# A change to a kernel

A Trainium2 kernel in Tile. Each change is traced through the code before it is run; then its result is given, and at the end why.

## The inputs

The reference program's inputs, by name, type and shape:

~~~text
x: float32 [4, 512, 512]
ctx_2048: float32 [4, 1024, 512]
mask_BxS2_bf1: bool [4, 1024]
L0_attn_wq_comp: float32 [512, 128]
L0_attn_wq_up: float32 [128, 2048]
L0_attn_wk: float32 [512, 128]
L0_attn_wv: float32 [512, 128]
L0_attn_q_norm_w: float32 [128]
L0_attn_k_norm_w: float32 [128]
L0_attn_sink_logit: float32 [16]
L0_attn_out_w1: float32 [4, 512, 512]
L0_attn_out_w2: float32 [2048, 512]
L0_xattn_Wq: float32 [512, 512]
L0_xattn_Wk: float32 [512, 128]
L0_xattn_Wv: float32 [512, 128]
L0_xattn_Wo: float32 [512, 512]
L0_ffn_w_gate: float32 [2048, 512]
L0_ffn_w_up: float32 [2048, 512]
L0_ffn_w_down: float32 [512, 2048]
~~~

## The kernel

This version passes the check below. Parts that the changes do not touch are left out, as marked.

~~~python
import math
from contextlib import ExitStack
import numpy as np
import concourse.bass as bass
import concourse.tile as tile
from concourse import mybir
from concourse.bass import ts
from concourse.masks import make_identity
from concourse._compat import with_exitstack
F32 = mybir.dt.float32
F32R = mybir.dt.float32r
BF16 = mybir.dt.bfloat16
U32 = mybir.dt.uint32
U8 = mybir.dt.uint8
AF = mybir.ActivationFunctionType
ALU = mybir.AluOpType
AX = mybir.AxisListType
PSUM = bass.MemoryType.PSUM
P = 128
B, T, D = 4, 512, 512
NT = B * T // P
QT = T // P
DC = D // P
G = 4
HG = 4
HEADS = G * HG
KEYS = 1024
KT = KEYS // P
DH = 32
FF = 2048
FC = FF // P
LN_EPS = 1e-5
RMS_EPS = 1e-6
Q_EPS = 1e-5
NEG = -1e30
FAR = -(2.0 ** 100)
MAGIC = 12582912.0
HAD_SCALE = float(np.float32(1.0 / np.sqrt(FF)))
R_POS, R_OFF, R_TOP = 3 * DH, 3 * DH + 2, 3 * DH + 3
# ... lines 40 to 47 left out
):
    nc = tc.nc
    const = ctx.enter_context(tc.tile_pool(name="const", bufs=1))
    resid = ctx.enter_context(tc.tile_pool(name="resid", bufs=1))
    small = ctx.enter_context(tc.tile_pool(name="small", bufs=4))
    xres = resid.tile([P, NT, D], F32, name="xres")
    for t in range(QT):
        nc.sync.dma_start(out=xres[:, t, :], in_=x[0, ts(t, P)])
    ident = const.tile([P, P], F32, name="ident")
    make_identity(nc, ident)
    ident_b = const.tile([P, P], BF16, name="ident_b")
    nc.vector.tensor_copy(ident_b, ident)
    neghalf = const.tile([P, QT], F32, name="neghalf")
    nc.gpsimd.memset(neghalf, -0.5)
    least = const.tile([P, 2, QT], F32, name="least")
    nc.gpsimd.memset(least[:, 0], LN_EPS)
    nc.gpsimd.memset(least[:, 1], Q_EPS)
    def power_neg_half(dst, src):
        nc.gpsimd.tensor_tensor(dst, src, neghalf[:, :src.shape[1]], ALU.pow)
    def row_stats(t0, n):
        stats = small.tile([P, QT, 6], F32, name="stats", bufs=2)
        mv = small.tile([P, QT, 2], F32, name="mv")
        for i in range(n):
            nc.vector.bn_stats(stats[:, i, :], xres[:, t0 + i, :])
            nc.vector.bn_aggr(mv[:, i, :], stats[:, i, :])
        return mv
    def layernorm_stats(t0, n):
        mv = row_stats(t0, n)
        veps = small.tile([P, QT], F32, name="veps")
        rstd = small.tile([P, QT], F32, name="rstd")
        nc.vector.tensor_scalar(veps[:, :n], mv[:, :n, 1], LN_EPS, None, ALU.add)
        power_neg_half(rstd[:, :n], veps[:, :n])
        return mv, rstd
    def norm_of(t0, n):
        mv = row_stats(t0, n)
        veps, rstd, shift = (
            small.tile([P, QT], F32, name=name, bufs=1) for name in ("veps2", "rstd2", "shift")
# ... lines 85 to 93 left out
    def norm_rows(dst, t, i, rstd, shift):
        nc.scalar.activation(
            dst, xres[:, t, :], AF.Identity, bias=shift[:, i:i + 1], scale=rstd[:, i:i + 1]
        )
    def normalize(dst, t, i, mv, rstd):
        nc.vector.tensor_scalar(
            dst, xres[:, t, :], mv[:, i, 0:1], rstd[:, i:i + 1], ALU.subtract, ALU.mult
        )
    def transpose_rows(pool, src, dst, tag="tr", copy=None):
        ps = pool.tile([P, DC, P], F32, tag=tag, name="tr_ps")
        for c in range(DC):
            nc.tensor.transpose(ps[:, c, :], src[:, ts(c, P)], ident)
        (copy or nc.scalar.copy)(dst, ps)
    dram = ctx.enter_context(tc.tile_pool(name="dram", bufs=1, space=bass.MemoryType.DRAM))
    ternary = {
        "g": dram.tile([P, DC, FF], BF16, name="tern_g"),
        "u": dram.tile([P, DC, FF], BF16, name="tern_u"),
        "d": dram.tile([P, FC, D], BF16, name="tern_d"),
    }
    steps = const.tile([P, 3], F32, name="steps")
    magic = const.tile([P, 3], F32, name="magic")
    for i, value in enumerate((MAGIC, MAGIC + 127.0, 127.0)):
        nc.gpsimd.memset(magic[:, i:i + 1], value)
    xw = ctx.enter_context(tc.tile_pool(name="xw", bufs=1))
    cxp = ctx.enter_context(tc.tile_pool(name="cxp", bufs=2))
    wk_sb = xw.tile([P, DC, P], F32, name="wk_sb")
    wv_sb = xw.tile([P, DC, P], F32, name="wv_sb")
    wq_sb = xw.tile([P, HG, DC, P], F32, name="wq_sb")
    wo_sb = xw.tile([P, HG, D], F32, name="wo_sb")
    ones32 = xw.tile([P, DH], F32, name="ones32")
    nc.gpsimd.memset(ones32, 1.0)
    some_all = xw.tile([P, B], F32, name="some_all")
    key_rows = dram.tile([B, 2, KEYS], F32R, name="key_rows")
    query_rows = dram.tile([HG, 3, G, T], F32R, name="query_rows")
# ... lines 128 to 142 left out
    bank, values_pool = {}, {}
    def some_bank(shape, name):
        return bank["pool"].tile(shape, F32, tag=bank["tag"], name=name)
    def move(out, in_, by=None):
        (by or nc.sync).dma_start(out=out.bitcast(F32), in_=in_.bitcast(F32))
    def transpose4(src, dst, copy):
        ps = some_bank([P, DC, P], "tr_ps")
        for c in range(DC):
            nc.tensor.transpose(ps[:, c, :], src[:, ts(c, P)], ident)
        copy(dst, ps)
    class KeysValues:
        def __init__(self, b):
            self.b, self.cxT, self.kH = b, {}, {}
            self.kL = bx.tile([P, KEYS], F32R, name="kL", bufs=2)
            self.cx = self.load(0)
        def load(self, quarter):
            cxs = []
            for i in range(2):
                cx = cxp.tile([P, D], F32, name="cx")
                at = (2 * quarter + i) * P
                nc.sync.dma_start(out=cx, in_=context[self.b, at:at + P])
                cxs.append(cx)
            return cxs
        def turn(self, quarter):
            self.cxT[quarter] = bx.tile([P, DC, 2 * P], F32, name="cxT", bufs=2)
            for i, cx in enumerate(self.cx):
                transpose4(
                    cx, self.cxT[quarter][:, :, ts(i, P)],
                    nc.vector.tensor_copy if i % 2 else nc.scalar.copy,
                )
            if quarter < 3:
                self.cx = self.load(quarter + 1)
        def keys(self, quarter):
# ... lines 176 to 182 left out
            if quarter % 2 == 0:
                self.kH[half] = bx.tile([P, T], F32R, tag="t", name="kH", bufs=3)
# ... lines 185 to 190 left out
        def send(self, half, by=None):
            ks, at = kss[self.b % 2], ts(half, T)
            for r, src in ((0, self.kH[half]), (2 * DH, self.kH[half]), (DH, self.kL[:, at])):
                for g in range(G):
                    move(ks[r:r + DH, g, at], src[g * DH:(g + 1) * DH, :], by)
        def rows(self):
            ks = kss[self.b % 2]
            for r, n, of in ((R_POS, 2, 0), (R_OFF, 1, 1)):
                for i in range(n):
                    move(
                        ks[r + i:r + i + 1, :, :],
                        key_rows[self.b:self.b + 1, of].unsqueeze(1).to_broadcast([1, G, KEYS]),
                        nc.gpsimd,
                    )
        def values(self, quarter):
            if quarter == 0:
                self.va = values_pool["bp"].tile([P, KT, P], F32, name="va", bufs=2)
            v_ps = some_bank([P, 2, P], "v_ps")
            for i in range(2):
                for c in range(DC):
                    nc.tensor.matmul(
                        v_ps[:, i, :], lhsT=self.cxT[quarter][:, c, ts(i, P)], rhs=wv_sb[:, c, :],
                        start=(c == 0), stop=(c == DC - 1),
                    )
            nc.scalar.copy(self.va[:, 2 * quarter:2 * quarter + 2, :], v_ps)
    def rows_of(b):
        hT = bx.tile([P, DC, T], F32, name="h2T")
# ... lines 218 to 220 left out
        for i in range(QT + 1):
            if i < QT:
                h = bx.tile([P, D], F32, name="h2", bufs=2)
# ... lines 224 to 228 left out
    def queries(m, half):
        b, hh = divmod(m, HG)
        if half == 0:
            qHs[m] = bx.tile([P, T], F32R, tag="t", name="qH", bufs=3)
            qLs[m] = bx.tile([P, T], F32R, name="qL", bufs=3)
        qH, qL, at = qHs[m], qLs[m], ts(half, 2 * P)
# ... lines 235 to 244 left out
    def send_queries(m, by=None):
        qs = qss[m % HG]
        for r, src in ((0, qHs[m]), (DH, qHs[m]), (2 * DH, qLs[m])):
            for g in range(G):
                move(qs[r:r + DH, g, :], src[g * DH:(g + 1) * DH, :], by)
    def scale_of(amax, factor):
        inv = small.tile([P, QT], F32, tag="qinv", name="qinv")[:, :amax.shape[1]]
        nc.vector.reciprocal(inv, amax)
        nc.vector.tensor_scalar(inv, inv, 128.0 * factor, None, ALU.mult)
        return inv
    def quantize(dst, src, inv):
        nc.scalar.activation(src, src, AF.Identity, bias=magic[:, 0:1], scale=inv)
        nc.scalar.activation(dst, src, AF.Relu, bias=magic[:, 1:2], scale=-1.0)
    def take_back(dst, src):
        nc.scalar.activation(dst, src, AF.Identity, bias=magic[:, 2:3], scale=-1.0)
    xqTs, sgus = {}, {}
    sgu_all = const.tile([P, 2, NT], F32, name="sgu_all")
    def ffn_rows(t0, n, pool, tags, bufs, places):
        rstd, shift = norm_of(t0, n)
        yield
        h = pool.tile([P, n, D], F32, tag=tags[0], name="h3", bufs=bufs[0])
# ... lines 266 to 268 left out
        peaks = small.tile([P, 2, QT], F32, name="peaks", bufs=1)
        nc.scalar.copy(peaks[:, 1], least[:, 1])
        for i in range(n):
            nc.vector.tensor_reduce(
                peaks[:, 0, i:i + 1], h[:, i, :], AX.X, ALU.max, apply_absolute_value=True
            )
        amax, inv = (small.tile([P, QT], F32, name=name, bufs=1) for name in ("amax1", "inv1"))
# ... lines 276 to 284 left out
        xq = pool.tile([P, n, D], BF16, tag=tags[1], name="xq", bufs=bufs[1])
# ... lines 286 to 290 left out
        for i0 in range(0, n, 2):
            yield
            ps = bank["pool"].tile([P, 2, DC, P], BF16, tag=bank["tag"], name="xq_ps")
            for i in range(2):
                for c in range(DC):
                    nc.tensor.transpose(ps[:, i, c, :], xq[:, i0 + i, ts(c, P)], ident_b)
            to = places(i0)
            take_back(to, ps)
            for i in range(2):
                xqTs[t0 + i0 + i] = to[:, i]
    def butterfly(src, dst, n):
        a, o = (
            z.rearrange("p (n two s) i -> p n two (s i)", two=2, s=1 << n) for z in (src, dst)
        )
        nc.vector.tensor_tensor(o[:, :, 0, :], a[:, :, 0, :], a[:, :, 1, :], ALU.add)
        nc.vector.tensor_tensor(o[:, :, 1, :], a[:, :, 0, :], a[:, :, 1, :], ALU.subtract)
    class Tile:
        def __init__(self, t):
            self.t, self.u_ps, self.sl = t, {}, {}
        def gated_mm(self, n):
            if n == 0:
                self.mid = bw.tile([P, FC, P], F32, tag="qs3", name="mid")
            g_ps = gup.tile([P, 512], F32, tag="gu", name="g_ps")
            u_ps = gup.tile([P, 512], F32, tag="gu", name="u_ps")
            for acc, w in ((g_ps, wT["g"]), (u_ps, wT["u"])):
                for c in range(DC):
                    nc.tensor.matmul(
                        acc, lhsT=xqTs[self.t][:, c, :], rhs=w[c][:, ts(n, 512)],
                        start=(c == 0), stop=(c == DC - 1),
                    )
            self.u_ps[n], self.sl[n] = u_ps, cxp.tile([P, 512], F32, tag="cx", name="sl")
            nc.scalar.activation(self.sl[n], g_ps, AF.Silu, scale=sgus[self.t][:, 0:1])
        def gated_mul(self, n):
            u_ps, sl = self.u_ps[n], self.sl[n]
            nc.vector.scalar_tensor_tensor(
                self.mid[:, 4 * n:4 * n + 4, :], u_ps.rearrange("p (f i) -> p f i", i=P),
                sgus[self.t][:, 1:2], sl.rearrange("p (f i) -> p f i", i=P), ALU.mult, ALU.mult
            )
        def first(self, half):
            if half == 0:
                self.mix = bw.tile([P, FC, P], F32, tag="qs2", name="mix")
            butterfly(self.mid[:, ts(half, 8), :], self.mix[:, ts(half, 8), :], 0)
        def turn(self, q):
            if q == 0:
                self.mT = {}
            self.mT[q] = c2.tile([P, 4, P], F32, name="mT")
            transpose_rows(
                ctr, self.mix[:, 4 * q:4 * q + 4, :].rearrange("p f i -> p (f i)"), self.mT[q]
            )
        def inner(self, q):
            if q == 0:
                self.y = [
                    c1.tile([P, FC, P], F32, name=f"y{i}", bufs=2) for i in range(2)
                ]
            y_ps = cmm.tile([P, 4, P], F32, tag="mm", name="y_ps")
            for k in range(4):
                nc.tensor.matmul(
                    y_ps[:, k, :], lhsT=self.mT[q][:, k, :], rhs=had, start=True, stop=True
                )
            nc.scalar.copy(self.y[0][:, 4 * q:4 * q + 4, :], y_ps)
        def outer(self, n):
            butterfly(self.y[(n + 1) % 2], self.y[n % 2], n)
        def peak(self):
            self.yf = self.y[1].rearrange("p f i -> p (f i)")
            amax = small.tile([P, 1], F32, tag="amax2", name="amax2")
            nc.vector.tensor_reduce(amax, self.yf, AX.X, ALU.max, apply_absolute_value=True)
            nc.vector.tensor_scalar(amax, amax, HAD_SCALE, Q_EPS, ALU.mult, ALU.max)
            inv = scale_of(amax, HAD_SCALE)
            self.sd = small.tile([P, 1], F32, tag="sd", name="sd")
            nc.vector.tensor_tensor(self.sd, steps[:, 2:3], amax, ALU.mult)
            self.inv2 = inv
        def by_vector(self, half):
            return self.t == NT - 1 and half == 1
        def quantize(self, half):
            if half == 0:
                self.yq = c2.tile([P, FF], BF16, name="yq")
                self.yqT = c2.tile([P, FC, P], BF16, name="yqT")
            at = ts(half, FF // 2)
            yq, yf = self.yq[:, at], self.yf[:, at]
            if self.by_vector(half):
                nc.vector.tensor_scalar(yf, yf, self.inv2, MAGIC, ALU.mult, ALU.add)
                nc.vector.tensor_scalar(yq, yf, MAGIC + 127.0, MAGIC, ALU.min, ALU.subtract)
            else:
                quantize(yq, yf, self.inv2)
        def back(self, q):
            ps = cmm.tile([P, 8, P], BF16, tag="mm", name="yq_ps")
            for k in range(8):
                nc.tensor.transpose(ps[:, k, :], self.yq[:, ts(8 * q + k, P)], ident_b)
            if self.by_vector(q):
                nc.vector.tensor_copy(self.yqT[:, 8 * q:8 * q + 8, :], ps)
            else:
                take_back(self.yqT[:, 8 * q:8 * q + 8, :], ps)
        def down(self):
            self.d_ps = cdp.tile([P, D], F32, name="d_ps") if self.t != NT - 2 else \
                gup.tile([P, D], F32, tag="gu", name="d_ps")
            for f in range(FC):
                nc.tensor.matmul(
                    self.d_ps, lhsT=self.yqT[:, f, :], rhs=wT["d"][f],
                    start=(f == 0), stop=(f == FC - 1),
                )
        def result(self):
            res = c2.tile([P, D], F32, name="res")
            nc.vector.scalar_tensor_tensor(
                res, self.d_ps, self.sd, xres[:, self.t, :], ALU.mult, ALU.add
            )
            b, i = divmod(self.t, QT)
            nc.sync.dma_start(out=out[b, i * P:(i + 1) * P, :], in_=res)
    with tc.tile_pool(name="aw", bufs=1) as aw, tc.tile_pool(name="akv", bufs=2) as akv, \
            tc.tile_pool(name="a2", bufs=2) as a2, \
            tc.tile_pool(name="aq", bufs=1, space=PSUM) as qp, \
            tc.tile_pool(name="asc", bufs=1, space=PSUM) as scp, \
            tc.tile_pool(name="af", bufs=2, space=PSUM) as fp:
        early, late = ExitStack(), ExitStack()
        ap = early.enter_context(tc.tile_pool(name="ap", bufs=2, side="right"))
        wqc_sb = aw.tile([P, DC, P], F32, name="wqc_sb")
        nc.sync.dma_start(out=wqc_sb, in_=wq_comp.rearrange("(c p) n -> p c n", p=P))
        wkv_sb = aw.tile([P, DC, 2 * P], F32, name="wkv_sb")
        nc.sync.dma_start(out=wkv_sb[:, :, 0:P], in_=wk.rearrange("(c p) n -> p c n", p=P))
        nc.sync.dma_start(out=wkv_sb[:, :, P:2 * P], in_=wv.rearrange("(c p) n -> p c n", p=P))
        cos_sb = aw.tile([P, QT, 64], F32, name="cos_sb")
        nc.sync.dma_start(out=cos_sb, in_=c_cos.rearrange("(t p) n -> p t n", p=P))
        sin_sb = aw.tile([P, QT, 64], F32, name="sin_sb")
        nc.sync.dma_start(out=sin_sb, in_=c_sin.rearrange("(t p) n -> p t n", p=P))
        kq_col = aw.tile([P, 2], F32, name="kq_col")
        nc.sync.dma_start(out=kq_col[:, 0:1], in_=k_norm_w.rearrange("(p o) -> p o", o=1))
        nc.sync.dma_start(out=kq_col[:, 1:2], in_=q_norm_w.rearrange("(p o) -> p o", o=1))
        kw_col = aw.tile([P, 1], F32, name="kw_col")
        nc.vector.scalar_tensor_tensor(
            kw_col, kq_col[:, 0:1], 1.0 / math.sqrt(P), kq_col[:, 1:2], ALU.mult, ALU.mult
        )
        wqu_sb = aw.tile([P, HEADS * P], F32, name="wqu_sb")
        nc.sync.dma_start(out=wqu_sb, in_=wq_up)
        sink_sb = aw.tile([P, HEADS], F32, name="sink_sb")
        nc.sync.dma_start(out=sink_sb, in_=sink.partition_broadcast(P))
        nsink_sb = aw.tile([P, HEADS], F32, name="nsink_sb")
        nc.vector.tensor_scalar(nsink_sb, sink_sb, -1.0, None, ALU.mult)
        older = aw.tile([P, P], F32, name="older")
        nc.gpsimd.memset(older, 0.0)
        nc.gpsimd.affine_select(
            out=older, in_=older, compare_op=ALU.is_ge, fill=1.0, base=0,
            pattern=[[-1, P]], channel_multiplier=1,
        )
        older_t = aw.tile([P, P], F32, name="older_t")
        nc.gpsimd.memset(older_t, 1.0)
        nc.gpsimd.affine_select(
            out=older_t, in_=older_t, compare_op=ALU.is_gt, fill=0.0, base=0,
            pattern=[[-1, P]], channel_multiplier=1,
        )
        newer_t = aw.tile([P, P], F32, name="newer_t")
        nc.gpsimd.memset(newer_t, 0.0)
        nc.gpsimd.affine_select(
            out=newer_t, in_=newer_t, compare_op=ALU.is_gt, fill=1.0, base=0,
            pattern=[[-1, P]], channel_multiplier=1,
        )
        neg_sb = aw.tile([P, P], F32, name="neg_sb")
        nc.gpsimd.memset(neg_sb, NEG)
        def heads(ap):
            return ap.unsqueeze(1).to_broadcast([P, HG, P])
        def of_tile(t, qt):
            return lambda lo, hi: t[:, qt, lo:hi].unsqueeze(1).to_broadcast([P, HG, hi - lo])
        def of_tiles(t, i0, n):
            return lambda lo, hi: t[:, i0:i0 + n, lo:hi]
        def rope(dst, src, n, cos, sin):
            sq = a2.tile([P, n, P], F32, tag="sq", name="sq", bufs=1)
            nc.scalar.activation(sq, src, AF.Square)
            nc.scalar.copy(dst[:, :, 64:P], src[:, :, 64:P])
            ra = a2.tile([P, n, 64], F32, tag="ra", name="ra", bufs=1)
            rb = a2.tile([P, n, 64], F32, tag="rb", name="rb", bufs=1)
            nc.vector.tensor_tensor(ra, src[:, :, 0:64], cos(0, 64), ALU.mult)
            nc.vector.tensor_tensor(rb[:, :, 0:32], src[:, :, 32:64], sin(0, 32), ALU.mult)
            nc.vector.tensor_tensor(rb[:, :, 32:64], src[:, :, 0:32], sin(32, 64), ALU.mult)
            nc.vector.tensor_tensor(dst[:, :, 0:64], ra, rb, ALU.add)
            ss = small.tile([P, HG], F32, tag="ss", name="ss")
            nc.vector.tensor_reduce(ss[:, :n], sq, AX.X, ALU.add)
            nc.vector.tensor_scalar(ss[:, :n], ss[:, :n], 1.0 / P, RMS_EPS, ALU.mult, ALU.add)
            rs = small.tile([P, HG], F32, tag="rs", name="rs")
            power_neg_half(rs[:, :n], ss[:, :n])
            return rs
        made = {}
        def before(b):
            hT = ap.tile([P, DC, T], F32, name="hT", bufs=1)
            at_once = 1 if b == 0 else QT
            for i in range(QT):
                if i % at_once == 0:
                    mv, rstd = layernorm_stats(b * QT + i, at_once)
                h = ap.tile([P, D], F32, name="h", bufs=1) if b else a2.tile([P, D], F32, tag="q", name="h")
                normalize(h, b * QT + i, i % at_once, mv, rstd)
                if b:
                    yield
                transpose_rows(fp, h, hT[:, :, ts(i, P)], tag="f")
                if b == 0:
                    yield
            qc_ps = fp.tile([P, T], F32, tag="f", name="qc_ps")
            for c in range(DC):
                nc.tensor.matmul(
                    qc_ps, lhsT=wqc_sb[:, c, :], rhs=hT[:, c, :], start=(c == 0), stop=(c == DC - 1)
                )
                if c == 1:
                    yield
            qcT = akv.tile([P, T], F32, name="qcT")
            nc.scalar.copy(qcT, qc_ps)
            yield
            v = akv.tile([P, QT, P], F32, name="v")
            kn = ap.tile([P, QT, P], F32, name="kn", bufs=1)
            for i0 in (0, 2):
                kv_ps = fp.tile([P, 2, 2 * P], F32, tag="f", name="kv_ps")
                for i in range(2):
                    for c in range(DC):
                        nc.tensor.matmul(
                            kv_ps[:, i, :], lhsT=hT[:, c, ts(i0 + i, P)], rhs=wkv_sb[:, c, :],
                            start=(c == 0), stop=(c == DC - 1),
                        )
                    if i == 0:
                        yield
                nc.scalar.copy(v[:, i0:i0 + 2, :], kv_ps[:, :, P:2 * P])
                rs = rope(
                    kn[:, i0:i0 + 2, :], kv_ps[:, :, 0:P], 2,
                    of_tiles(cos_sb, i0, 2), of_tiles(sin_sb, i0, 2),
                )
                nc.gpsimd.tensor_tensor(
                    kn[:, i0:i0 + 2, :], kn[:, i0:i0 + 2, :],
                    rs[:, :2].unsqueeze(2).to_broadcast([P, 2, P]), ALU.mult,
                )
                yield
            ktr = fp.tile([P, QT, P], F32, tag="f", name="ktr")
            for i in range(QT):
                nc.tensor.transpose(ktr[:, i, :], kn[:, i, :], ident)
            kT = akv.tile([P, T], F32, name="kT")
            nc.vector.tensor_scalar(
                kT, ktr.rearrange("p t k -> p (t k)"), kw_col, None, ALU.mult
            )
            made[b] = qcT, kT, v
            yield
        wf = aw.tile([P, HEADS, D], F32, name="wf")
        def fold():
            w2s = {}
            def turned(n):
                g, h = divmod(n, HG)
                if h == 0:
                    w2s[g] = ap.tile([P, DC, D], F32, name="w2")
                    nc.sync.dma_start(
                        out=w2s[g], in_=out_w2[g * D:(g + 1) * D].rearrange("(c p) o -> p c o", p=P)
                    )
                w1 = ap.tile([P, D], F32, name="w1")
                nc.sync.dma_start(out=w1, in_=out_w1[g, ts(h, P)])
                w1T = ap.tile([P, DC, P], F32, name="w1T")
                transpose_rows(fp, w1, w1T, tag="y", copy=nc.vector.tensor_copy)
                return w1T
            w1T = turned(0)
            yield
            for n in range(HEADS):
                after = turned(n + 1) if n + 1 < HEADS else None
                f_ps = fp.tile([P, D], F32, tag="y", name="f_ps")
                for c in range(DC):
                    nc.tensor.matmul(
                        f_ps, lhsT=w1T[:, c, :], rhs=w2s[n // HG][:, c, :],
                        start=(c == 0), stop=(c == DC - 1),
                    )
                    yield
                nc.scalar.copy(wf[:, n, :], f_ps)
                w1T = after
        def project(t, attnT):
            y = fp.tile([P, D], F32, tag="y", name="y")
            for h in range(HEADS):
                nc.tensor.matmul(
                    y, lhsT=attnT[:, h, :], rhs=wf[:, h, :], start=(h == 0), stop=(h == HEADS - 1)
                )
                yield
            nc.vector.tensor_tensor(xres[:, t, :], y, xres[:, t, :], ALU.add)
        def ternary_weights():
            ones = aw.tile([P, 1], F32, name="ones")
            nc.gpsimd.memset(ones, 1.0)
            invs = aw.tile([P, 3], F32, name="invs")
            def chunk(n, k):
                raw = ap.tile([P, 4, 512], F32, tag="w2", name="raw")
                w = (w_gate, w_up, w_down)[n]
                of = w[:, ts(k, 512)] if n == 2 else w[ts(k, 512)]
                nc.sync.dma_start(out=raw, in_=of.rearrange("(r p) n -> p r n", p=P))
                return raw
            for n in range(3):
                part = small.tile([P, 8], F32, tag="part", name="part", bufs=1)
                for k in range(4):
                    raw = chunk(n, k)
                    for h in range(2):
                        nc.vector.tensor_reduce(
                            part[:, 2 * k + h:2 * k + h + 1], raw[:, 2 * h:2 * h + 2, :], AX.XY, ALU.add,
                            apply_absolute_value=True,
                        )
                    yield
                tot_ps = fp.tile([P, 8], F32, tag="f", name="tot_ps")
                nc.tensor.matmul(
                    tot_ps, lhsT=ones.to_broadcast([P, P]), rhs=part, start=True, stop=True
                )
                mean = small.tile([P, 1], F32, tag="mean", name="mean", bufs=1)
                nc.vector.tensor_reduce(mean, tot_ps, AX.X, ALU.add)
                nc.vector.tensor_scalar(mean, mean, 1.0 / (FF * D), Q_EPS, ALU.mult, ALU.max)
                nc.vector.tensor_scalar(steps[:, n:n + 1], mean, 1.0 / 128.0, None, ALU.mult)
                nc.vector.reciprocal(invs[:, n:n + 1], mean)
            def half_chunk(n, k, h):
                raw = ap.tile([P, 2, 512], F32, tag="w2", name="raw")
                w = (w_gate, w_up, w_down)[n]
                of = w[h * 2 * P:(h + 1) * 2 * P, ts(k, 512)] if n == 2 else \
                    w[k * 512 + h * 2 * P:k * 512 + (h + 1) * 2 * P]
                nc.scalar.dma_start(out=raw, in_=of.rearrange("(r p) n -> p r n", p=P))
                return raw
            for n, dst in enumerate(ternary.values()):
                for k in range(4):
                    tern = ap.tile([P, 4, 512], BF16, name="tern", bufs=1)
                    for h in range(2):
                        r = half_chunk(n, k, h)
                        nc.vector.tensor_scalar(r, r, invs[:, n:n + 1], -1.0, ALU.mult, ALU.max)
                        nc.vector.tensor_scalar(r, r, 1.0, MAGIC, ALU.min, ALU.add)
                        nc.vector.tensor_scalar(
                            tern[:, 2 * h:2 * h + 2, :], r, MAGIC, None, ALU.subtract
                        )
                        yield
                    for c0 in (0, 2):
                        st = ap.tile([P, 2, 512], BF16, tag="w1", name="wst")
                        for r in range(4):
                            nc.sync.dma_start_transpose(
                                out=st[:, :, ts(r, P)], in_=tern[:, r, ts(c0 // 2, 2 * P)]
                            )
                        to = dst[:, 4 * k + c0:4 * k + c0 + 2, :] if n == 2 else \
                            dst[:, c0:c0 + 2, ts(k, 512)]
                        nc.sync.dma_start(out=to, in_=st)
                    yield
        def mask_rows():
            rows = ap.tile([B, 2, KEYS], F32R, tag="hT", name="rows", bufs=1)
            both = rows.bitcast(F32)
            mask_u8 = ap.tile([B, KEYS], U8, tag="h", name="mask_u8", bufs=1)
# ... lines 621 to 623 left out
            some = small.tile([B, 1], F32, name="some", bufs=1)
            nc.vector.tensor_copy(both[:, 1], mask_u8)
            nc.vector.tensor_reduce(some, both[:, 1], AX.X, ALU.max)
            nc.vector.tensor_scalar(both[:, 1], both[:, 1], 1.0, -FAR, ALU.subtract, ALU.mult)
            nc.vector.tensor_scalar(rows, both, some, None, ALU.mult)
            yield
            move(key_rows, rows)
            rows = ap.tile([HG * 3, G, T], F32R, tag="hT", name="rows", bufs=1)
# ... lines 632 to 634 left out
            yield
            nc.gpsimd.tensor_copy(rows, rows.bitcast(F32))
            yield
            move(query_rows.rearrange("h r g t -> (h r) g t"), rows)
            some_ps = fp.tile([P, B], F32, tag="f", name="some_ps")
            nc.tensor.matmul(
                some_ps, lhsT=some.to_broadcast([B, P]), rhs=ident[:B, :B], start=True, stop=True
            )
            nc.vector.tensor_copy(some_all, some_ps)
            yield
        class Unit:
            def __init__(self, n):
                self.t, self.g = divmod(n, G)
                self.b, self.qt = divmod(self.t, QT)
            def queries(self):
                q_ps = qp.tile([P, HG, P], F32, tag="q", name="q_ps")
                nc.tensor.matmul(
                    q_ps, lhsT=made[self.b][0][:, ts(self.qt, P)], rhs=wqu_sb[:, ts(self.g, HG * P)],
                    start=True, stop=True,
                )
                self.q = a2.tile([P, HG, P], F32, name="q")
                self.rs = rope(self.q, q_ps, HG, of_tile(cos_sb, self.qt), of_tile(sin_sb, self.qt))
            def turn(self):
                tr = qp.tile([P, HG, P], F32, tag="q", name="qtr")
                for h in range(HG):
                    nc.tensor.transpose(tr[:, h, :], self.q[:, h, :], ident)
                self.qT = a2.tile([P, HG, P], F32, name="qT", bufs=1)
                nc.scalar.copy(self.qT, tr)
            def scores(self):
                g, qt, kT = self.g, self.qt, made[self.b][1]
                sc = scp.tile([P, HG, 2 * P], F32, name="sc")
                first = 1 if qt == 0 else 0
                for h in range(HG):
                    nc.tensor.matmul(
                        sc[:, h, first * P:], lhsT=self.qT[:, h, :],
                        rhs=kT[:, (qt - 1 + first) * P:(qt + 1) * P], start=True, stop=True,
                    )
                s = a2.tile([P, HG, P], F32, name="s")
                nc.scalar.copy(s, sc[:, :, P:2 * P])
                nc.vector.copy_predicated(
                    s, heads(older.bitcast(U32)), heads(neg_sb) if qt == 0 else sc[:, :, 0:P]
                )
                nm = small.tile([P, HG], F32, tag="nm", name="nm")
                nc.vector.tensor_reduce(nm, s, AX.X, ALU.max, negate=True)
                nc.vector.tensor_tensor(nm, nm, self.rs, ALU.mult)
                nc.vector.tensor_tensor(nm, nm, nsink_sb[:, ts(g, HG)], ALU.min)
                es = small.tile([P, HG], F32, tag="es", name="es")
                nc.vector.tensor_tensor(es, nm, sink_sb[:, ts(g, HG)], ALU.add)
                self.s, self.nm, self.es = s, nm, es
            def weights(self):
                s, nm, es = self.s, self.nm, self.es
                self.p = a2.tile([P, HG, P], F32, name="p")
                den = small.tile([P, HG], F32, tag="den", name="den")
# ... lines 688 to 692 left out
                nc.scalar.activation(es, es, AF.Exp)
                nc.vector.tensor_tensor(den, den, es, ALU.add)
                nc.vector.reciprocal(den, den)
                nc.gpsimd.tensor_tensor(
                    self.p, self.p, den.unsqueeze(2).to_broadcast([P, HG, P]), ALU.mult
                )
            def turn_weights(self):
                ptr = qp.tile([P, HG, P], F32, tag="p", name="ptr")
                for h in range(HG):
                    nc.tensor.transpose(ptr[:, h, :], self.p[:, h, :], ident)
                self.pT = a2.tile([P, 2, HG, P], F32, name="pT", bufs=1)
                nc.vector.tensor_tensor(self.pT[:, 1], ptr, heads(newer_t), ALU.mult)
                if self.qt > 0:
                    nc.vector.tensor_tensor(self.pT[:, 0], ptr, heads(older_t), ALU.mult)
            def values(self):
                v, qt = made[self.b][2], self.qt
                av = qp.tile([P, HG, P], F32, tag="p", name="av")
                nc.tensor.matmul(av, lhsT=v[:, qt, :], rhs=self.pT[:, 1], start=True, stop=(qt == 0))
                if qt > 0:
                    nc.tensor.matmul(
                        av, lhsT=v[:, qt - 1, :], rhs=self.pT[:, 0], start=False, stop=True
                    )
                if self.g == 0:
                    while self.t - 3 in behind:
                        fill(1)
                    attnTs[self.t] = a2.tile([P, HEADS, P], F32, name="attnT", bufs=3)
                nc.scalar.copy(attnTs[self.t][:, ts(self.g, HG), :], av)
                if self.g == G - 1:
                    behind[self.t] = project(self.t, attnTs.pop(self.t))
        attnTs, behind = {}, {"fold": fold()}
        def fill(n):
            for _ in range(n):
                while behind:
                    first = next(iter(behind))
                    if next(behind[first], "end") != "end":
                        break
                    del behind[first]
        with tc.manual_schedule(engines={mybir.EngineType.PE, mybir.EngineType.Activation}):
            for i, _ in enumerate(before(0)):
                if i >= 5:
                    fill(2)
            units = [Unit(n) for n in range(NT * G)]
            def first_rows():
# ... lines 736 to 757 left out
            for n in range(len(units) + 2):
                if n == len(units) - 3:
# ... lines 760 to 762 left out
                    bx = late.enter_context(tc.tile_pool(name="bx", bufs=1, side="right"))
                    bank.update(pool=fp, tag="f")
                    first = KeysValues(0)
                    prep = first_rows()
                if n % (QT * G) == 0 and n // (QT * G) + 1 < B:
                    soon = before(n // (QT * G) + 1)
                many = "fold" in behind
                if n < len(units):
                    units[n].turn()
                if 1 <= n <= len(units):
                    units[n - 1].weights()
                fill(2)
                if n + 1 < len(units):
                    units[n + 1].queries()
                next(soon, None)
                if n < len(units):
                    units[n].scores()
                fill(2 if many else 1)
                if not many and n >= len(units) - 1:
                    next(prep, None)
                if n >= 2:
                    units[n - 2].values()
                fill(1 if many else 1 + n % 2)
                if not many:
                    next(prep, None)
                fill(1 if many else 0)
                if 1 <= n <= len(units):
                    units[n - 1].turn_weights()
                fill(1 if many else 0)
                if n == QT * G:
                    cross_weights()
# ... lines 794 to 796 left out
            for _ in prep:
                pass
            while behind:
                fill(1)
    bw = ctx.enter_context(tc.tile_pool(name="bw", bufs=1))
    wT = {}
    def ternary_load(which):
        if which == "u":
            wT[which] = []
            for i in range(2):
                w = bw.tile([P, DC // 2, FF], BF16, tag=f"qs{i}", name=f"w_u{i}")
                nc.sync.dma_start(out=w, in_=ternary[which][:, 2 * i:2 * i + 2, :])
                wT[which] += [w[:, 0], w[:, 1]]
        else:
            shape, tag = ([P, DC, FF], "ks0") if which == "g" else ([P, FC, D], "ks1")
            w = bw.tile(shape, BF16, tag=tag, name=f"w_{which}")
            for n in range(4):
                at = ts(n, shape[1] // 4)
                nc.sync.dma_start(out=w[:, at], in_=ternary[which][:, at])
            wT[which] = [w[:, c] for c in range(shape[1])]
    with tc.tile_pool(name="b1", bufs=1) as b1, \
            tc.tile_pool(name="b2", bufs=2) as b2, \
            tc.tile_pool(name="bp", bufs=6) as bp, \
            tc.tile_pool(name="bsm", bufs=3, space=PSUM) as smp, \
            tc.tile_pool(name="bo", bufs=1, space=PSUM) as op:
        scores_pool = ExitStack()
        stp = scores_pool.enter_context(tc.tile_pool(name="bst", bufs=2, space=PSUM, side="right"))
        bank.update(pool=smp, tag="sm")
        values_pool["bp"] = b2
        for n in range(2):
            kss.append(bw.tile([P, G, KEYS], F32R, name=f"ks{n}"))
        for hh in range(HG):
            qss.append(bw.tile([P, G, T], F32R, name=f"qs{hh}"))
        send_queries(0)
        first.rows()
        for hh in range(HG):
            if hh == 1:
                first.send(0, nc.gpsimd)
            move(qss[hh][R_POS:R_OFF + 1, :, :], query_rows[hh], nc.gpsimd)
        ones_row = query_rows[0, 2].rearrange("g t -> (g t)")[0:KEYS].partition_broadcast(2)
        for n in range(2):
            for g in range(G):
                move(kss[n][R_TOP:R_TOP + 2, g, :], ones_row, nc.gpsimd)
        def row_max(m, i):
            b, hh = divmod(m, HG)
            hf, g, qt = i // 16, i // 4 % 4, i % 4
            s_ps = smp.tile([P, T], F32, tag="sm", name="s_ps")
            nc.tensor.matmul(
                s_ps, lhsT=qss[hh][0:R_TOP, g, ts(qt, P)], rhs=kss[b % 2][0:R_TOP, g, ts(hf, T)],
                start=True, stop=True,
            )
            nc.vector.tensor_reduce(nms[m][:, qt, g, hf:hf + 1], s_ps, AX.X, ALU.max, negate=True)
        parts = small.tile([2 * G, 2], F32, name="parts", bufs=1)
        nc.vector.tensor_reduce(
            parts[:, 0:1], ident[:2 * G, 0:2 * G].rearrange("p (g h) -> p g h", h=2)[:, :, 1],
            AX.X, ALU.add,
        )
        nc.vector.tensor_scalar(parts[:, 1:2], parts[:, 0:1], -2.0, 1.0, ALU.mult, ALU.add)
        def merge(m):
            full = small.tile([P, QT, G, 2], F32, tag="nm3", name="nm3", bufs=2)
            both = nms[m].rearrange("p q g h -> p (q g) h").unsqueeze(2)
            nc.vector.tensor_reduce(
                full.rearrange("p q g h -> p (q g) h"), both.to_broadcast([P, QT * G, 2, 2]),
                AX.X, ALU.min,
            )
            nms[m] = full
        def shift(m):
            ps = smp.tile([2 * G, T], F32, tag="sm", name="nm_ps")
            for qt in range(QT):
                nc.tensor.transpose(
                    ps[:, ts(qt, P)], nms[m][:, qt].rearrange("p g h -> p (g h)"), ident
                )
            nmT = bx.tile([2 * G, T], F32R, tag="t", name="nmT", bufs=3)
            nc.scalar.copy(nmT, ps)
            nc.scalar.activation(
                nmT.bitcast(F32), nmT.bitcast(F32), AF.Copy, scale=parts[:, 1:2]
            )
            nc.vector.scalar_tensor_tensor(
                nmT, ps, parts[:, 0:1], nmT.bitcast(F32), ALU.mult, ALU.add
            )
            for g in range(G):
                move(qss[m % HG][R_TOP:R_TOP + 2, g, :], nmT[2 * g:2 * g + 2, :])
        def scores(m, kt, i):
            b, hh = divmod(m, HG)
            ks = kss[b % 2]
            st = stp.tile([P, 2, T], F32, name="st")
            for g in (2 * i, 2 * i + 1):
                nc.tensor.matmul(
                    st[:, g % 2, :], lhsT=ks[0:R_TOP + 2, g, ts(kt, P)],
                    rhs=qss[hh][0:R_TOP + 2, g, :], start=True, stop=False,
                )
            return st
        def weights(m, kt, sts):
# ... lines 890 to 897 left out
            for st in sts:
                p = bp.tile([P, 2, T], F32, name="p2")
                nc.scalar.activation(p, st, AF.Exp)
                ps.append(p)
            if kt == 1:
                sums[m] = [b1.tile([P, 2, T], F32, name=f"sum{i}") for i in range(2)]
# ... lines 904 to 910 left out
        def weigh(m, kt, ps):
            va = batches[m // HG].va
            if kt == 0:
                accs[m] = op.tile([P, T], F32, name="o_ps")
# ... lines 915 to 920 left out
            if kt == KT - 1:
                oTs[m] = b2.tile([P, T], F32, name="oT")
                nc.scalar.copy(oTs[m], accs[m])
        def divide(m, ps):
            den = smp.tile([P, T], F32, tag="sm", name="den")
            terms = [sums[m]] if m < SETS - 1 else [ps, sums[m]]
            for of in terms:
                for g in range(G):
                    nc.tensor.matmul(
                        den[g * DH:(g + 1) * DH, :], lhsT=ones32, rhs=of[g // 2][:, g % 2, :],
                        start=(of is terms[0]), stop=(of is terms[-1]),
                    )
            recs[m] = bx.tile([P, T], F32, tag="t", name="rec", bufs=3)
            nc.scalar.copy(recs[m], den)
        def spread(m):
            sums_to, sums_of[m] = (
                dram.tile([G, T], F32, name=f"sums_{w}", bufs=2) for w in ("to", "of")
            )
            nc.sync.dma_start(
                out=sums_to, in_=recs[m].rearrange("(g d) t -> g d t", d=DH)[:, 0, :]
            )
            recs[m] = bx.tile([P, G * T // P], F32, name="spread")
            nc.sync.dma_start(
                out=recs[m], in_=sums_to.rearrange("g (a b) -> (g a) b", b=G * T // P)
            )
        def reciprocals(m):
            nc.vector.reciprocal(recs[m], recs[m])
            nc.sync.dma_start(
                out=sums_of[m].rearrange("g (a b) -> (g a) b", b=G * T // P), in_=recs[m]
            )
            recs[m] = bx.tile([P, T], F32, tag="t", name="rec", bufs=3)
            for g in range(G):
                nc.sync.dma_start(
                    out=recs[m][g * DH:(g + 1) * DH, :], in_=sums_of[m][g].partition_broadcast(DH)
                )
        def quotients(m):
            nc.gpsimd.tensor_tensor(oTs[m], oTs[m], recs[m], ALU.mult)
        def quotient(m, qt):
            rec, o = recs[m][:, ts(qt, P)], oTs[m][:, ts(qt, P)]
            nc.vector.reciprocal(rec, rec)
            nc.vector.tensor_tensor(o, o, rec, ALU.mult)
        def output(m, qts, sets=1):
            for qt in qts:
                y_ps = smp.tile([P, D], F32, tag="sm", name="xo_ps")
                for n in range(m, m + sets):
                    nc.tensor.matmul(
                        y_ps, lhsT=oTs[n][:, ts(qt, P)], rhs=wo_sb[:, n % HG, :],
                        start=(n == m), stop=(n == m + sets - 1),
                    )
                t = m // HG * QT + qt
                nc.vector.tensor_tensor(xres[:, t, :], y_ps, xres[:, t, :], ALU.add)
        nms, sums, accs, oTs, recs, sums_of = ({} for _ in range(6))
        SETS = B * HG
        extra = {}
        def plan(step, what, *args):
            extra.setdefault(step, []).append(lambda: what(*args))
        batches = {0: first}
        def side_work(b, what, quarter):
            if b not in batches:
                batches[b] = KeysValues(b)
                batches[b].rows()
            getattr(batches[b], what)(quarter)
            if what == "keys" and quarter % 2:
                batches[b].send(quarter // 2)
        def side_queries(m, half):
            if half == 0:
                nms[m] = small.tile([P, QT, G, 2], F32, tag="nm2", name="nm2", bufs=2)
            queries(m, half)
            if half == 1:
                send_queries(m)
# ... lines 991 to 1008 left out
        def side_rows(pair):
            def place(i0):
                if "to" not in row_steps:
                    row_steps["to"] = xw.tile([P, 2 * QT, DC, P], BF16, tag="wq_sb", name="xqT")
                return row_steps["to"][:, 2 * pair - 4:2 * pair - 2]
            if pair not in row_steps:
                if pair < 2:
                    xqT = xw.tile([P, 2, DC, P], BF16, tag=("wk_sb", "wv_sb")[pair], name="xqT")
# ... lines 1017 to 1026 left out
        with tc.manual_schedule(engines={mybir.EngineType.PE}):
            nms[0] = small.tile([P, QT, G, 2], F32, tag="nm2", name="nm2", bufs=2)
# ... lines 1029 to 1078 left out
            gup = ctx.enter_context(tc.tile_pool(name="cgu", bufs=4, space=PSUM, side="right"))
# ... lines 1080 to 1094 left out
    with tc.tile_pool(name="c1", bufs=1) as c1, \
            tc.tile_pool(name="c2", bufs=2) as c2, \
            tc.tile_pool(name="ctr", bufs=1, space=PSUM) as ctr, \
            tc.tile_pool(name="cdp", bufs=1, space=PSUM) as cdp, \
            tc.tile_pool(name="cmm", bufs=2, space=PSUM) as cmm, \
# ... lines 1100 to 1102 left out
        had = c1.tile([P, P], F32, name="had")
        nc.scalar.dma_start(out=had, in_=c_had)
        class Nothing:
            def __getattr__(self, name):
                return lambda *args: None
        def tile_at(t):
            return tiles[t] if 0 <= t < NT else Nothing()
        last_xqT = c1.tile([P, QT, DC, P], BF16, name="xqT")
# ... lines 1111 to 1114 left out
        bank.update(pool=cmm, tag="mm")
# ... lines 1116 to 1173 left out
_INS = [
# ... lines 1175 to 1179 left out
def kernel(**inputs):
# ... lines 1181 to 1187 left out
    for name, a in {**given, **_shape_constants()}.items():
        a = np.ascontiguousarray(a)
        arrays[f"in_{name}"] = a
        args.append(
            nc.dram_tensor(f"in_{name}", a.shape, mybir.dt.from_np(a.dtype), kind="ExternalInput").ap()
        )
    args.append(nc.dram_tensor("out_0", (B, T, D), F32, kind="ExternalOutput").ap())
# ... lines 1195 to 1199 left out
~~~

## The check

Each version is built for the chip and then run in the instruction-level simulator with its race detector on. The run must end, and the outputs must be finite and agree with the reference within bounds. A version can fail by a data race, a semaphore race, a deadlock, NaN or inf, wrong values, a read of memory that it has not written, or a refusal by the build. The simulator fills memory that was never written with NaN and refuses most reads of bytes that still belong to an earlier tile. Tile gives a tile its slot at its first write; tiles of one tag take their slots in the order in which the code first writes them, while other ready work may be reordered; a deadlock over slots is found when the kernel is built. The race detector takes semaphore waits and drains, with what follows from them, as order. Queue order serves between TensorE's matmuls and transposes, except in the row-tile case below; on another engine it does not order a compute instruction's write after an earlier compute instruction's read, whatever the distance. It also counts as data races, when nothing orders them, two engines on one PSUM bank and 32-partition quadrant, reads included; two matmuls from different row tiles of one tiling mode into one bank and quadrant; and two Pool instructions in which different Q7 cores both read or both write the same 16 partitions, the cores being counted from each operand's start partition. A wait on an engine's compute instruction covers its earlier compute instructions. Most reads of SBUF or PSUM bytes last written under another tensor's name are refused, padding included.

## Change 1, to the kernel above

~~~diff
--- before.py
+++ after.py
@@ -411,7 +411,7 @@
         nc.sync.dma_start(out=cos_sb, in_=c_cos.rearrange("(t p) n -> p t n", p=P))
         sin_sb = aw.tile([P, QT, 64], F32, name="sin_sb")
         nc.sync.dma_start(out=sin_sb, in_=c_sin.rearrange("(t p) n -> p t n", p=P))
-        kq_col = aw.tile([P, 2], F32, name="kq_col")
+        kq_col = aw.tile([P, 3], F32, name="kq_col")
         nc.sync.dma_start(out=kq_col[:, 0:1], in_=k_norm_w.rearrange("(p o) -> p o", o=1))
         nc.sync.dma_start(out=kq_col[:, 1:2], in_=q_norm_w.rearrange("(p o) -> p o", o=1))
         kw_col = aw.tile([P, 1], F32, name="kw_col")
@@ -430,19 +430,16 @@
             out=older, in_=older, compare_op=ALU.is_ge, fill=1.0, base=0,
             pattern=[[-1, P]], channel_multiplier=1,
         )
-        older_t = aw.tile([P, P], F32, name="older_t")
-        nc.gpsimd.memset(older_t, 1.0)
-        nc.gpsimd.affine_select(
-            out=older_t, in_=older_t, compare_op=ALU.is_gt, fill=0.0, base=0,
-            pattern=[[-1, P]], channel_multiplier=1,
-        )
         newer_t = aw.tile([P, P], F32, name="newer_t")
         nc.gpsimd.memset(newer_t, 0.0)
         nc.gpsimd.affine_select(
             out=newer_t, in_=newer_t, compare_op=ALU.is_gt, fill=1.0, base=0,
             pattern=[[-1, P]], channel_multiplier=1,
         )
-        neg_sb = aw.tile([P, P], F32, name="neg_sb")
+        either_t = aw.tile([P, P], F32, name="either_t")
+        nc.vector.tensor_copy(either_t[0:64], newer_t[0:64])
+        nc.vector.tensor_scalar(either_t[64:P], newer_t[64:P], -1.0, 1.0, ALU.mult, ALU.add)
+        neg_sb = kq_col[:, 2:3]
         nc.gpsimd.memset(neg_sb, NEG)
         def heads(ap):
             return ap.unsqueeze(1).to_broadcast([P, HG, P])
@@ -672,7 +669,7 @@
                 s = a2.tile([P, HG, P], F32, name="s")
                 nc.scalar.copy(s, sc[:, :, P:2 * P])
                 nc.vector.copy_predicated(
-                    s, heads(older.bitcast(U32)), heads(neg_sb) if qt == 0 else sc[:, :, 0:P]
+                    s, heads(older.bitcast(U32)), neg_sb.unsqueeze(1).to_broadcast([P, HG, P]) if qt == 0 else sc[:, :, 0:P]
                 )
                 nm = small.tile([P, HG], F32, tag="nm", name="nm")
                 nc.vector.tensor_reduce(nm, s, AX.X, ALU.max, negate=True)
@@ -701,25 +698,45 @@
                 for h in range(HG):
                     nc.tensor.transpose(ptr[:, h, :], self.p[:, h, :], ident)
                 self.pT = a2.tile([P, 2, HG, P], F32, name="pT", bufs=1)
-                nc.vector.tensor_tensor(self.pT[:, 1], ptr, heads(newer_t), ALU.mult)
+                nc.vector.tensor_tensor(
+                    self.pT[:, 1], ptr, heads(either_t if self.qt > 0 else newer_t), ALU.mult
+                )
                 if self.qt > 0:
-                    nc.vector.tensor_tensor(self.pT[:, 0], ptr, heads(older_t), ALU.mult)
+                    for at in (slice(0, 64), slice(64, P)):
+                        nc.vector.tensor_tensor(
+                            self.pT[at, 0, :, at], ptr[at, :, at], self.pT[at, 1, :, at],
+                            ALU.subtract,
+                        )
             def values(self):
                 v, qt = made[self.b][2], self.qt
-                av = qp.tile([P, HG, P], F32, tag="p", name="av")
-                nc.tensor.matmul(av, lhsT=v[:, qt, :], rhs=self.pT[:, 1], start=True, stop=(qt == 0))
+                if self.g == 0 and qt > 0:
+                    mixed[0] = a2.tile([P, P], F32, name="mixed", bufs=1)
+                    nc.gpsimd.tensor_copy(mixed[0][0:64], v[0:64, qt])
+                    nc.gpsimd.tensor_copy(mixed[0][64:P], v[64:P, qt - 1])
+                avs = [
+                    pool.tile([P, HG, 64], F32, tag=tag, name="av")
+                    for pool, tag in ((qp, "p"), (fp, "f"))
+                ]
+                halves = slice(0, 64), slice(64, P)
+                for av, at in zip(avs, halves):
+                    nc.tensor.matmul(
+                        av, lhsT=mixed[0] if qt > 0 else v[:, 0, :], rhs=self.pT[:, 1, :, at],
+                        start=True, stop=(qt == 0),
+                    )
                 if qt > 0:
-                    nc.tensor.matmul(
-                        av, lhsT=v[:, qt - 1, :], rhs=self.pT[:, 0], start=False, stop=True
-                    )
+                    for av, at, of in zip(avs, halves, (qt - 1, qt)):
+                        nc.tensor.matmul(
+                            av, lhsT=v[at, of, :], rhs=self.pT[at, 0, :, at], start=False, stop=True
+                        )
                 if self.g == 0:
                     while self.t - 3 in behind:
                         fill(1)
                     attnTs[self.t] = a2.tile([P, HEADS, P], F32, name="attnT", bufs=3)
-                nc.scalar.copy(attnTs[self.t][:, ts(self.g, HG), :], av)
+                for av, at in zip(avs, halves):
+                    nc.scalar.copy(attnTs[self.t][:, ts(self.g, HG), at], av)
                 if self.g == G - 1:
                     behind[self.t] = project(self.t, attnTs.pop(self.t))
-        attnTs, behind = {}, {"fold": fold()}
+        attnTs, behind, mixed = {}, {"fold": fold()}, {}
         def fill(n):
             for _ in range(n):
                 while behind:
~~~

### Trace

1. Hunks in order.
- `kq_col` grows from [P, 2] to [P, 3].
- `older_t` and its two Pool instructions go. `either_t` [P, P] is built by two VectorE instructions from `newer_t`. `neg_sb` becomes `kq_col[:, 2:3]`.
- `copy_predicated` reads `neg_sb` as a broadcast column when qt == 0.
- `turn_weights`: `pT[:, 1]` uses `either_t` for qt > 0, and `pT[:, 0]` is written only in two diagonal 64×64 blocks.
- `values`: new SBUF tile `mixed` (a2, bufs=1). `av` splits into two [P, 4, 64] PSUM tiles, tag "p" of `qp` and tag "f" of `fp`. There are four matmuls and two copies.
- New dict `mixed`.

2. `neg_sb`. Pool writes column 2 of `kq_col` under that tile's name; the DMAs write columns 0 and 1. `scalar_tensor_tensor` reads only `[:, 0:1]` and `[:, 1:2]`. The shape [P, 1] unsqueezes to [P, 1, 1] and broadcasts to [P, 4, 128], a float32 SBUF operand from partition 0 like the mask. Every byte read comes from `nc.gpsimd.memset(neg_sb, NEG)`.

3. Masks. `newer_t` keeps 0 where p − j > 0 and is 1 where p ≤ j; `older_t` was 1 where p > j. In `ptr`, p is the key index and j the query. `either_t` equals newer for p < 64 and 1 − newer = older for p ≥ 64. Each builder instruction has one tensor input, with input and output on the same partitions. All 128 rows are written before `turn_weights`.

4. Does the split reproduce the sum? The target is Σ_{p≤j} ptr·v[p, qt] + Σ_{p>j} ptr·v[p, qt−1].
- `mixed` holds v[p, qt] for p < 64 and v[p, qt−1] for p ≥ 64. The first matmul gives the newer terms of low keys and the older terms of high keys.
- Missing are the older terms with p < 64 (p > j forces j < 64) and the newer terms with p ≥ 64 (p ≤ j forces j ≥ 64).
- `pT[0:64, 0, :, 0:64]` = ptr − ptr·newer = ptr·older, paired with `of = qt - 1`.
- `pT[64:, 0, :, 64:]` = ptr − ptr·older = ptr·newer, paired with `of = qt`.
- The masks are 0 or 1, so the subtraction is exact.
- Sample p = 100, j = 10: either = 1, value v[100, qt−1], counted once. Sample p = 70, j = 90: either = 0, then picked up by the second half with v[70, qt].
- For qt == 0, `newer_t` and `v[:, 0, :]` give the old product column by column.

5. Unwritten bytes. The off-diagonal blocks of `pT[:, 0]` are never written, and the matmuls read exactly `self.pT[at, 0, :, at]`, the written blocks. The two copies cover `attnT[:, ts(g, 4), 0:64]` and `[64:128]`. The subtract has one PSUM input and one SBUF input, both starting at partition 0 or 64. Its read of `pT[at, 1]` after the VectorE write is tracked through the tile.

6. Row tiles. The K = 64 matmuls sit at rows 0 and 64, so they are two row tiles of one tiling mode. The first writes `avs[0]` in `qp`, the second `avs[1]` in `fp`; separate pools mean separate banks. `lhsT` and `rhs` start at the same partition, as the Trainium skill's "TensorE: Matmul & The Clock Gate" requires of the row position. Within one `av`, the K = 128 matmul and the K = 64 matmul belong to different tiling modes, outside the check's rule on "one tiling mode". Across units, the row-0 matmul always lands in tag "p" and the row-64 one in tag "f".

7. Other small-K writers of tag "f". `some_ps` has K = 4, a different mode, and is a different tile separated by a release after its copy.

8. Accumulation. Each `av` has its own bank, with `start=True` first. The other half's `start=True` clears bits only in its own bank, by the zero-region rule in the Trainium skill's "PSUM — Partial Sum Buffer". The output is 256 float32 columns, inside 512. Bank count stays at q, p, sc (2), f (2), y (2) = 8.

9. Slots of tag "f" (bufs=2). Can `avs[1]` wait on work issued later on the PE? `values` has no yield between its writes and copies except `fill(1)` in `while self.t - 3 in behind`, which advances `fold` or `project`, both on tag "y". In `before`, the tiles live across a yield are `qc_ps` (yield at c == 1) and `kv_ps` (yield at i == 0), one at a time. Trip with `qc_ps` open: `next(soon)` writes c = 0, 1 into slot A, `values` takes slot B and copies out, and the next trip finishes `qc_ps`. The open group keeps its bits, since B is another bank. `tot_ps` and `some_ps` are written and read with no yield between. `first_rows`, `keys` and `cross_weights` are partly left out; the printed `transpose4` and `KeysValues.values` consume their bank within the call. Two slots cover one held tile plus `av`.

10. `mixed` with bufs=1. It is written at g == 0 of tile t and read by the `values` of g = 0..3. For t = 1 these are units 4..7 at trips 6..9. The next `mixed` comes from unit 8 at trip 10, after every reader in code order. At t = 4 (qt = 0) none is made. On Pool, the neighbours are `self.p * den` of unit n−1 before and the next unit's `power_neg_half` after. The slot release needs unit n−3's matmuls from the previous trip, which depend on nothing later in the Pool queue.

11. Pool cores. The copies cover 0:64 and 64:128, with input and output from the same start. Counted from each start, cores 0–3 serve both, on disjoint partitions, so the two copies do not clash. `mixed[64:P]` is rewritten each time from start 64, by the same cores, after a slot release.

12. SBUF per partition: `either_t` replaces `older_t`, `neg_sb` frees 512 bytes, `mixed` adds 512, and `kq_col` grows 4 bytes inside its padding. The net is about zero. The removed `older_t` block carried only the wait of its single reader.

13. Weighing. No printed line shows a fault: values match, reads are covered, slots cycle. The riskiest new access is the pair of K = 64 matmuls from different row tiles, closed by `for pool, tag in ((qp, "p"), (fp, "f"))`. A smaller risk is tag "f" pressure from left-out `first_rows` steps. The forecast is a pass.

Verdict before the run: it passes the check (chance of passing: 76 in 100).

### Result

The version passed the check. It also gave the right result on a Trainium2 chip.

## Why change 1 passed

A near version failed with a data race:

~~~text
PsumBankConflict: PSUM bank conflict (core 0): PE WRITE(av_991) and the earlier PE WRITE(av_991) both use PSUM bank 1, partitions 0-31, and nothing orders them: the earlier instruction is PE instruction #275 and engine PE is only synchronized with PE instructions through #268. PSUM collision: two Tensor Engine matmuls from different row tiles (stationary operands at SBUF partitions 0 and 64, tiling mode 64x128) write the same PSUM bank quadrant (partitions 0-127 and 0-127) without ordering. The PE array runs different row tiles of one tiling mode concurrently; on trn2 this is NRT error 1004 (PSUM_COLLISION) at 4 or more fp32 columns per matmul and silently wrong sums at 1-2 columns.
[cut]
~~~

From that version to this one:

~~~diff
--- before.py
+++ after.py
@@ -710,18 +710,22 @@
             def values(self):
                 v, qt = made[self.b][2], self.qt
-                av = qp.tile([P, HG, P], F32, tag="p", name="av")
                 if self.g == 0 and qt > 0:
                     mixed[0] = a2.tile([P, P], F32, name="mixed", bufs=1)
                     nc.gpsimd.tensor_copy(mixed[0][0:64], v[0:64, qt])
                     nc.gpsimd.tensor_copy(mixed[0][64:P], v[64:P, qt - 1])
-                nc.tensor.matmul(
-                    av, lhsT=mixed[0] if qt > 0 else v[:, 0, :], rhs=self.pT[:, 1],
-                    start=True, stop=(qt == 0),
-                )
+                avs = [
+                    pool.tile([P, HG, 64], F32, tag=tag, name="av")
+                    for pool, tag in ((qp, "p"), (fp, "f"))
+                ]
+                halves = slice(0, 64), slice(64, P)
+                for av, at in zip(avs, halves):
+                    nc.tensor.matmul(
+                        av, lhsT=mixed[0] if qt > 0 else v[:, 0, :], rhs=self.pT[:, 1, :, at],
+                        start=True, stop=(qt == 0),
+                    )
                 if qt > 0:
-                    for at, of in ((slice(0, 64), qt - 1), (slice(64, P), qt)):
+                    for av, at, of in zip(avs, halves, (qt - 1, qt)):
                         nc.tensor.matmul(
-                            av[:, :, at], lhsT=v[at, of, :], rhs=self.pT[at, 0, :, at],
-                            start=False, stop=True,
+                            av, lhsT=v[at, of, :], rhs=self.pT[at, 0, :, at], start=False, stop=True
                         )
                 if self.g == 0:
@@ -729,5 +733,6 @@
                         fill(1)
                     attnTs[self.t] = a2.tile([P, HEADS, P], F32, name="attnT", bufs=3)
-                nc.scalar.copy(attnTs[self.t][:, ts(self.g, HG), :], av)
+                for av, at in zip(avs, halves):
+                    nc.scalar.copy(attnTs[self.t][:, ts(self.g, HG), at], av)
                 if self.g == G - 1:
                     behind[self.t] = project(self.t, attnTs.pop(self.t))
~~~

The riskiest place is the pair of matmuls `lhsT=v[at, of, :], rhs=self.pT[at, 0, :, at]`. Each contracts over 64 partitions, one from partition 0 and one from partition 64. That makes them two row tiles of one tiling mode.

The deciding rule stands in the check and in the near version's message, and the Trainium skill's "PSUM — Partial Sum Buffer" agrees. Different row tiles of one tiling mode may not write one bank and quadrant without a wait or an explicit drain between them, and queue order does not count as either.

The near version kept one tile, `av = qp.tile([P, HG, P], F32, tag="p", name="av")`, 512 float32 columns or one bank. It sent both matmuls into `av[:, :, at]`. The columns were disjoint, but both wrote partitions 0-127. The message names that pair: two PE writes of `av_991` in bank 1, "stationary operands at SBUF partitions 0 and 64, tiling mode 64x128".

This version gives each half its own tile through `for pool, tag in ((qp, "p"), (fp, "f"))`, so the two writes land in different banks. Each tile holds 4 × 64 = 256 columns and opens its own group with `start=True`. The kernel before the change had only 128-partition matmuls into `av`, so no such pair existed there. The chip run of this version also gave the right result.

The trace in hindsight. Step 6 decided it by placing the two row tiles in separate banks, the very pair that the near version's message names.

Step 10's count of units and trips holds, but its Pool neighbours are false in code order. In trip n, `units[n + 1].queries()` issues its `power_neg_half` after the `self.p * den` of unit n−1 and before the copies into `mixed`, not after them. The error does not touch the verdict.

Step 9 rested on left-out lines of `first_rows`, `keys` and `cross_weights`, and step 12 guessed that `kq_col` grows inside padding. The successful build settles both: two slots of tag "f" suffice and SBUF fits.

To carry over. When a matmul is split into pieces of one tiling mode that contract over different partition ranges, such as 0:64 and 64:128, check that no two of them write one PSUM bank and quadrant without a wait or an explicit drain between them. Disjoint columns of one bank on the same quadrants still collide.
